# A change to a kernel

A Trainium2 kernel in raw Bass. Each change is traced through the code before it is run; then its result is given, and at the end why.

## The inputs

From the reference program:

~~~python
kernel_name = 'mk_seq_preln_d1_jaxref_r8_549cf1'
_drawn_inputs = setup_inputs
def setup_inputs(seed: int=0):
    np.random.seed(seed)
    _w = jnp.asarray
    def _L0_attn_setup():
        import jax, jax.numpy as jnp
        import numpy as np
        EPS = 1e-05
        HEADS = 16
        DIM_HEAD = 64
        SCALE = DIM_HEAD ** (-0.5)
        def _layernorm(x, g, b):
            mu = jnp.mean(x, axis=-1, keepdims=True)
            var = jnp.var(x, axis=-1, keepdims=True)
            return (x - mu) * jax.lax.rsqrt(var + EPS) * g + b
        key = jax.random.key(seed)
        ks = jax.random.split(key, 4)
        b, n, dim = (2, 256, 128)
        inner = HEADS * DIM_HEAD
        x = jax.random.normal(ks[0], (b, n, dim), dtype=jnp.float32)
        Wq = jax.random.normal(ks[1], (dim, inner), dtype=jnp.float32) * dim ** (-0.5)
        Wkv = jax.random.normal(ks[2], (dim, 2 * DIM_HEAD), dtype=jnp.float32) * dim ** (-0.5)
        Wo = jax.random.normal(ks[3], (inner, dim), dtype=jnp.float32) * inner ** (-0.5)
        return {'x': x, 'ln1_g': jnp.ones((dim,), jnp.float32), 'ln1_b': jnp.zeros((dim,), jnp.float32), 'Wq': Wq, 'Wkv': Wkv, 'Wo': Wo, 'ln2_g': jnp.ones((dim,), jnp.float32), 'ln2_b': jnp.zeros((dim,), jnp.float32)}
    _L0_attn_in = _L0_attn_setup()
    def _L0_ffn_setup():
        import jax, jax.numpy as jnp
        import numpy as np
        H = 128
        F = 512
        E = 8
        TOP_K = 2
        B, S = (1, 256)
        key = jax.random.key(seed)
        k0, k1, k2, k3 = jax.random.split(key, 4)
        hidden_states = jax.random.normal(k0, (B, S, H), dtype=jnp.float32)
        gate_w = jax.random.normal(k1, (E, H), dtype=jnp.float32) * 0.02
        gate_up_w = jax.random.normal(k2, (E, 2 * F, H), dtype=jnp.float32) * 0.02
        down_w = jax.random.normal(k3, (E, H, F), dtype=jnp.float32) * 0.02
        return {'hidden_states': hidden_states, 'gate_w': gate_w, 'gate_up_w': gate_up_w, 'down_w': down_w}
    _L0_ffn_in = _L0_ffn_setup()
    _d = {'L0_attn_x': _L0_attn_in['x'], 'L0_attn_ln1_g': _L0_attn_in['ln1_g'], 'L0_attn_ln1_b': _L0_attn_in['ln1_b'], 'L0_attn_Wq': _L0_attn_in['Wq'], 'L0_attn_Wkv': _L0_attn_in['Wkv'], 'L0_attn_Wo': _L0_attn_in['Wo'], 'L0_attn_ln2_g': _L0_attn_in['ln2_g'], 'L0_attn_ln2_b': _L0_attn_in['ln2_b'], 'L0_ffn_gate_w': _L0_ffn_in['gate_w'], 'L0_ffn_gate_up_w': _L0_ffn_in['gate_up_w'], 'L0_ffn_down_w': _L0_ffn_in['down_w']}
    _x0 = _d['L0_attn_x']
    _d['L0_attn_x'] = jax.random.normal(jax.random.fold_in(jax.random.key(seed), 1), (4, 512, 128), dtype=_x0.dtype)
    del _x0
    return _d
def setup_inputs(seed=0):
    import zlib
    import numpy as np
    out = dict(_drawn_inputs(seed))
    spreads = {'L0_attn_ln1_g': (1.0, 0.2),
     'L0_attn_ln1_b': (0.0, 0.1),
     'L0_attn_ln2_g': (1.0, 0.2),
     'L0_attn_ln2_b': (0.0, 0.1)}
    factors = {'L0_ffn_gate_w': 8.0, 'L0_ffn_gate_up_w': 8.0, 'L0_ffn_down_w': 8.0}
    for name, (base, spread) in spreads.items():
        noise = np.random.default_rng([zlib.crc32(name.encode()), seed]).standard_normal(out[name].shape)
        drawn = base * np.exp(spread * noise) if base else spread * noise
        out[name] = jnp.asarray(drawn.astype(out[name].dtype))
    for name, factor in factors.items():
        out[name] = (out[name] * factor).astype(out[name].dtype)
    return out
~~~

## The kernel

This version passes the check below. Parts that the changes do not touch are left out, as marked.

~~~python
from contextlib import ExitStack
import concourse.bass as bass
from concourse import mybir
F32 = mybir.dt.float32
F32R = mybir.dt.float32r
ALU = mybir.AluOpType
ACT = mybir.ActivationFunctionType
AX_X = mybir.AxisListType.X
P = 128
HEADS = 16
DH = 64
EPS = 1e-5
UH = 8
# ... lines 14 to 19 stand in the diff
    slots, lead = UH * JT, MAX_LEAD
    placed = []
    def place(slot, order, kind, u, a):
        placed.append((slot, order, (kind, u, a)))
    for n, kind in enumerate(IN_STEPS):
        place(-1000 + n, 0, kind, 0, 0)
        for b in range(1, units // 2):
            place(2 * slots * (b - 1) + IN_AT[n], 4, kind, b, 0)
    for n, kind in enumerate(AFTER_STEPS):
        for b in range(units // 2 - 1):
            place(2 * slots * (b + 1) + AFTER_AT[n], 4, kind, b, 0)
# ... lines 31 to 37 stand in the diff
    for n in range(units * slots):
        u, a = divmod(n, slots)
        place(n, 0, "EXP", u, a)
        place(n - 16 - lead, 1, "MAX", u, a)
    for group in range(2 * units):
# ... lines 43 to 62 stand in the diff
    T = NB * S
    TPB = S // P
    E = gate_wT.shape[1]
    F = gate_upT.shape[2] // 2
    FC = F // P
    UNITS = NB * HEADS // UH
    PAIRS = HEADS // 2
    SCALE = float(DH) ** -0.5
    assert D == P and S == 4 * P and JT == TPB and UNITS == 2 * NB
    x_t = x.rearrange("b (t p) d -> b p t d", p=P)
    out_t = out.rearrange("b (t p) d -> b p t d", p=P)
    combine_rows = nc.dram_tensor("combine_rows", [E, T], F32).ap()
    steps = attention_schedule(UNITS)
    last_unit = UNITS - 1
    with ExitStack() as whole:
        def sb(stack, name, shape, dt=F32):
            return stack.enter_context(nc.sbuf_tensor(name, shape, dt))
        def ps(stack, name, shape):
            return stack.enter_context(nc.psum_tensor(name, shape, F32))
        def sem(name):
            return whole.enter_context(nc.semaphore(name))
# ... lines 84 to 86 left out
        moments = sb(whole, "moments", [P, TPB, 2])
        var_eps = sb(whole, "var_eps", [P, TPB])
        rstd = sb(whole, "rstd", [P, TPB])
        x1 = sb(whole, "x1", [P, NB * TPB, P])
        yT = sb(whole, "yT", [P, S])
        z = sb(whole, "z", [P, TPB, P])
        x3 = sb(whole, "x3", [P, TPB, P])
        x3T = sb(whole, "x3T", [P, T])
        g2 = sb(whole, "g2", [P, P])
        b2 = sb(whole, "b2", [P, P])
        gw = sb(whole, "gw", [P, E])
        tri = sb(whole, "tri", [P, E, E])
        most = sb(whole, "most", [P, TPB])
        over = sb(whole, "over", [P, TPB])
        pr = sb(whole, "pr", [P, TPB, E])
        cmp = sb(whole, "cmp", [P, TPB, E, E])
        eqs = sb(whole, "eqs", [P, TPB, E, E])
# ... lines 104 to 109 stand in the diff
        consts2_in = sem("consts2_in")
        ln_stats = sem("ln_stats")
        ln_rstd = sem("ln_rstd")
        dve_own = sem("dve_own")
        pool_own = sem("pool_own")
        y_ready = sem("y_ready")
        y_turned = sem("y_turned")
        z_ready = sem("z_ready")
        y_normed = sem("y_normed")
        y_added = sem("y_added")
        x3_ready = sem("x3_ready")
        x3_turned = sem("x3_turned")
        x3T_ready = sem("x3T_ready")
        logit_mm = sem("logit_mm")
        logit_less = sem("logit_less")
        prob_exp = sem("prob_exp")
        comb_ready = sem("comb_ready")
# ... lines 127 to 132 stand in the diff
            count["dve"] += 1
            dve.wait_ge(dve_own, count["dve"])
        def link_pool(pool, ins):
            ins.then_inc(pool_own, 1)
            count["pool"] += 1
            pool.wait_ge(pool_own, count["pool"])
        def ln_moments(dve, tile):
            for t in range(TPB):
                last = nc.vector.bn_stats(stats[:, t, :], tile[:, t, :])
            link(dve, last)
            for t in range(TPB):
                last = nc.vector.bn_aggr(moments[:, t, :], stats[:, t, :])
            last.then_inc(ln_stats, 1)
# ... lines 146 to 150 left out
        def ln_apply(dve, dst, src):
            count["ln"] += 1
            dve.wait_ge(ln_rstd, count["ln"])
            for t in range(TPB):
                last = nc.vector.tensor_scalar(dst[:, t, :], src[:, t, :], moments[:, t, 0:1], rstd[:, t:t + 1],
# ... lines 156 to 160 left out
        def after_tensor(pe, kind, b, bank):
            if kind == "YT":
                pe.wait_ge(y_ready, b + 1)
                for t in range(TPB):
                    last = nc.tensor.transpose(bank[:, t * P:(t + 1) * P], yT[:, t * P:(t + 1) * P], ident[:, :])
                last.then_inc(y_turned, 1)
            if kind == "X3T":
                pe.wait_ge(x3_ready, b + 1)
                for t in range(TPB):
                    last = nc.tensor.transpose(bank[:, t * P:(t + 1) * P], x3[:, t, :], ident[:, :])
                last.then_inc(x3_turned, 1)
            if kind == "LOGIT":
# ... lines 173 to 175 left out
                for t in range(TPB):
                    last = nc.tensor.matmul(bank[:, t * E:(t + 1) * E], x3T[:, b * S + t * P:b * S + (t + 1) * P],
                                            gw[:, :], start=True, stop=True)
                last.then_inc(logit_mm, 1)
            if kind == "ROWS":
                pe.wait_ge(comb_ready, b + 1)
                for t in range(TPB):
                    last = nc.tensor.transpose(bank[0:E, t * P:(t + 1) * P], comb[:, t, :], ident[:, :])
                last.then_inc(comb_turned, 1)
        def after_scalar(act, kind, b, bank):
# ... lines 186 to 192 left out
            if kind == "CHOOSE0":
                act.wait_ge(logit_less, b + 1)
                nc.scalar.activation(pr[:, :, :], pr[:, :, :], ACT.Exp).then_inc(prob_exp, 1)
            if kind == "ROWS":
# ... lines 197 to 199 left out
                nc.scalar.activation(combT[:, :], bank[0:E, :], ACT.Copy).then_inc(combT_ready, 1)
# ... lines 201 to 213 left out
        def after_vector(dve, kind, b, bank):
# ... lines 215 to 220 left out
            if kind == "XSTAT":
                dve.wait_ge(y_added, b + 1)
                ln_moments(dve, tiles)
            if kind == "XNORM":
# ... lines 225 to 227 left out
            if kind == "CHOOSE0":
                logits = bank[:, 0:TPB * E].rearrange("p (t e) -> p t e", e=E)
                dve.wait_ge(logit_mm, b + 1)
                link(dve, nc.vector.tensor_reduce(most[:, :], logits, AX_X, ALU.max))
                nc.vector.tensor_tensor(pr[:, :, :], logits, most[:, :].unsqueeze(2).broadcast_to([P, TPB, E]),
                                        ALU.subtract).then_inc(logit_less, 1)
            if kind == "CHOOSE1":
                dve.wait_ge(prob_exp, b + 1)
                link(dve, nc.vector.tensor_reduce(most[:, :], pr[:, :, :], AX_X, ALU.add))
# ... lines 237 to 252 stand in the diff
                link(dve, nc.vector.reciprocal(over[:, :], most[:, :]))
                if b >= 1:
                    dve.wait_ge(comb_turned, b)
# ... lines 256 to 261 stand in the diff
                sp.dma_start(combine_rows[:, b * S:(b + 1) * S], combT[:, :]).then_inc(rows_out, 16)
        with ExitStack() as att:
            gcol = sb(att, "gcol", [P, 1])
            bcol = sb(att, "bcol", [P, 1])
            xn = x3
            xnT = z[:, :, :].rearrange("p t d -> p (t d)")
            xh = sb(att, "xh", [P, 2, S], F32R)
            xl = sb(att, "xl", [P, 2, S], F32R)
            khh = sb(att, "khh", [P, 2, S], F32R)
            kly = sb(att, "kly", [P, 2, S], F32R)
            v = sb(att, "v", [P, 2, TPB, DH])
            wqh = sb(att, "wqh", [P, HEADS * DH], F32R)
            wql = sb(att, "wql", [P, HEADS * DH], F32R)
            wkh = sb(att, "wkh", [P, P], F32R)
            wkl = sb(att, "wkl", [P, P], F32R)
            wvh = sb(att, "wvh", [P, DH], F32R)
# ... lines 278 to 291 stand in the diff
            raw = sb(att, "raw", [P, RAW_SLOTS, S])
            ao = sb(att, "ao", [P, S])
            rinv = ao
            aoh = sb(att, "aoh", [P, 2, S], F32R)
            aol = sb(att, "aol", [P, 2, S], F32R)
# ... lines 297 to 299 left out
            wv_raw = prob[:, 1, 0, P:P + DH]
            hs_raw = prob[:, 1, 1, :].rearrange("p (u n) -> p u n", n=P)
            q_ps = ps(att, "q_ps", [P, S])
            max_ps = ps(att, "max_ps", [P, 2, S])
            s_ps = ps(att, "s_ps", [P, 2, S])
            pv_ps = ps(att, "pv_ps", [P, S])
            sum_ps = ps(att, "sum_ps", [P, S])
            y_ps = ps(att, "y_ps", [P, S])
            names = """wkv_in wq_in wo_in ones_set wkv_split wq_split wo_split headsel_set
                xn_ready x_turned xnT_sb xh_ready xl_ready k_mm kh_ready kl_ready v_mm v_ready
                q_mm q_hi q_lo q_top max_mm max_done shift_mm mrow_ready score_mm exp_done
                pv_mm raw_ready prob_folded head_sum sum_mm recip_done norm_mm ao_ready aoh_ready ao_split
                out_mm""".split()
            (wkv_in, wq_in, wo_in, ones_set, wkv_split, wq_split, wo_split, headsel_set,
             xn_ready, x_turned, xnT_sb, xh_ready, xl_ready, k_mm, kh_ready, kl_ready, v_mm, v_ready,
             q_mm, q_hi, q_lo, q_top, max_mm, max_done, shift_mm, mrow_ready, score_mm, exp_done,
             pv_mm, raw_ready, prob_folded, head_sum, sum_mm, recip_done, norm_mm, ao_ready, aoh_ready, ao_split,
             out_mm) = [sem(n) for n in names]
            mrow_in = [sem(f"mrow_in{n}") for n in range(2)]
            def vector_sums(head):
                return head // UH == last_unit and head % 2 == 1
            gpsimd_heads = [h for h in range(UNITS * UH) if not vector_sums(h)]
            vector_heads = [h for h in range(UNITS * UH) if vector_sums(h)]
            vec_sum = sem("vec_sum")
            def sums_done(eng, heads):
# ... lines 325 to 330 stand in the diff
                sp.dma_start(x1[:, 0:TPB, :], x_t[0]).then_inc(x1_in[0], 16)
                for dst, src in ((ident[:, :], eye), (gcol[:, :], ln1_g.rearrange("(p o) -> p o", o=1)),
                                 (bcol[:, :], ln1_b.rearrange("(p o) -> p o", o=1)),
                                 (hs_raw, head_rows), (sumsel[:, :, :], sum_rows)):
                    sp.dma_start(dst, src).then_inc(consts_in, 16)
                sp.dma_start(wk_raw[:, 0:DH], wkv[:, 0:DH]).then_inc(wkv_in, 16)
                sp.dma_start(wk_raw[:, DH:P], wkv[:, 0:DH]).then_inc(wkv_in, 16)
                sp.dma_start(wv_raw, wkv[:, DH:2 * DH]).then_inc(wkv_in, 16)
                sp.dma_start(wq_raw, wq).then_inc(wq_in, 16)
                sp.dma_start(wo_raw, wo.rearrange("(c p) n -> p c n", p=P)).then_inc(wo_in, 16)
                for b in range(1, NB):
                    sp.dma_start(x1[:, b * TPB:(b + 1) * TPB, :], x_t[b]).then_inc(x1_in[b], 16)
                for dst, src in ((g2[:, :], ln2_g.partition_broadcast(P)), (b2[:, :], ln2_b.partition_broadcast(P)),
                                 (gw[:, :], gate_wT), (tri[:, :, :], lower)):
                    sp.dma_start(dst, src).then_inc(consts2_in, 16)
                for kind, u, a in steps:
# ... lines 347 to 359 stand in the diff
                nc.gpsimd.memset(minus_half[:, :], -0.5).then_inc(half_set, 1)
                pool.wait_ge(half_set, 1)
                def split(raw_ap, high, low, done):
                    link_pool(pool, nc.gpsimd.tensor_scalar(high, raw_ap, 1.0, 1.0, ALU.mult, ALU.mult))
                    nc.gpsimd.tensor_tensor(low, raw_ap, high.bitcast(F32), ALU.subtract).then_inc(done, 1)
                for kind, u, a in steps:
                    if kind in ("STAT0", "STAT1"):
                        ln_rsqrt(pool)
                    if kind == "STAT1" and u == 0:
# ... lines 369 to 371 left out
                        pool.wait_ge(wq_in, 16)
                        for c in range(2):
                            half = slice(c * S, (c + 1) * S)
                            split(wq_raw[:, half], wqh[:, half], wql[:, half], wq_split)
# ... lines 376 to 383 stand in the diff
                            nc.gpsimd.tensor_scalar(headsel[:, :, :], hs_raw, 1.0, 1.0, ALU.mult,
                                                    ALU.mult).then_inc(headsel_set, 1)
                            pool.wait_ge(wo_in, 16)
                            split(wo_raw, woh[:, :, :], wol[:, :, :], wo_split)
                    if kind == "EXP" and a % JT == JT - 1:
                        head = u * UH + a // JT
                        if not vector_sums(head):
                            done = gpsimd_heads.index(head)
                            pool.wait_ge(exp_done, (head + 1) * JT)
# ... lines 393 to 397 left out
                            if head >= SUM_SLOTS:
                                pool.wait_ge(sum_mm, (head - SUM_SLOTS) // 4 + 1)
# ... lines 400 to 408 left out
            def _(dve):
                nc.vector.memset(kly[DH:DH + 2, :, :].bitcast(F32), 1.0).then_inc(ones_set, 1)
                for kind, u, a in steps:
# ... lines 412 to 423 left out
                    if kind == "XT":
# ... lines 425 to 430 left out
                        nc.vector.tensor_scalar(xnT[:, :], q_ps[:, :], gcol[:, :], bcol[:, :], ALU.mult,
                                                ALU.add).then_inc(xnT_sb, 1)
                    if kind == "KL":
                        dve.wait_ge(kh_ready, b + 1)
                        nc.vector.tensor_tensor(kly[0:DH, b % 2, :], q_ps[0:DH, :], khh[0:DH, b % 2, :].bitcast(F32),
                                                ALU.subtract).then_inc(kl_ready, 1)
                    if kind == "VC":
                        dve.wait_ge(v_mm, b + 1)
                        nc.vector.tensor_copy(v[:, b % 2, :, :],
                                              q_ps[:, 0:TPB * DH].rearrange("p (t d) -> p t d", d=DH)
                                              ).then_inc(v_ready, 1)
                    if kind == "QLO":
# ... lines 443 to 450 stand in the diff
                        head, it = divmod(k, JT)
                        group, i = divmod(head, 4)
                        dve.wait_ge(max_mm, k + 1)
                        if i == 0 and it == 0 and group >= 2:
                            dve.wait_ge(shift_mm, group - 1)
                        nc.vector.tensor_reduce(rowmax[:, group % 2, it, i:i + 1], max_ps[:, k % 2, :], AX_X,
                                                ALU.max).then_inc(max_done, 1)
                    if kind == "SHIFT":
                        group = 2 * u + a
                        dve.wait_ge(shift_mm, group + 1)
                        if group >= 1:
                            dve.wait_ge(mrow_in[(group - 1) % 2], 32 * ((group - 1) // 2 + 1))
                        nc.vector.tensor_scalar(mrow[:, 0, :], q_ps[0:4, :], -1.0, None,
                                                ALU.mult).then_inc(mrow_ready, 1)
                        dve.wait_ge(mrow_ready, 2 * group + 1)
                        nc.vector.scalar_tensor_tensor(out=mrow[:, 1, :], in0=q_ps[0:4, :], scalar=-1.0,
                                                       in1=mrow[:, 0, :].bitcast(F32), op0=ALU.mult,
                                                       op1=ALU.subtract).then_inc(mrow_ready, 1)
                    if kind == "EXP" and a % JT == JT - 1 and vector_sums(u * UH + a // JT):
                        head = u * UH + a // JT
                        dve.wait_ge(exp_done, (head + 1) * JT)
                        dve.wait_ge(sum_mm, (head - SUM_SLOTS) // 4 + 1)
                        nc.vector.tensor_reduce(psums[:, head % SUM_SLOTS, :],
# ... lines 474 to 489 stand in the diff
                    if kind == "NORM":
                        k = u * UP + a
                        dve.wait_ge(norm_mm, k + 1)
# ... lines 493 to 500 stand in the diff
                        k = u * UP + a
                        dve.wait_ge(aoh_ready, k + 1)
                        nc.vector.tensor_tensor(aol[:, k % 2, :], ao[:, :], aoh[:, k % 2, :].bitcast(F32),
                                                ALU.subtract).then_inc(ao_split, 1)
                    if kind in AFTER_STEPS:
                        after_vector(dve, kind, b, q_ps)
            @block.scalar
            def _(act):
                for kind, u, a in steps:
                    b = u
                    if kind == "XT":
                        act.wait_ge(xnT_sb, b + 1)
                        if b >= 2:
                            act.wait_ge(q_mm, (b - 1) * PAIRS)
                        nc.scalar.activation(xh[:, b % 2, :], xnT[:, :], ACT.Copy).then_inc(xh_ready, 1)
# ... lines 516 to 527 stand in the diff
                        head, jt = divmod(k, JT)
                        act.wait_ge(score_mm, k + 1)
                        if k == 0:
                            act.wait_ge(wkv_split, 2)
                            act.wait_ge(wq_split, 2)
# ... lines 533 to 540 left out
                        nc.scalar.activation(prob[:, head % 4, jt, :], s_ps[:, k % 2, :], ACT.Exp,
                                             scale=SCALE).then_inc(exp_done, 1)
                    if kind == "RAW":
                        k = u * UP + a
                        act.wait_ge(pv_mm, k + 1)
# ... lines 546 to 552 stand in the diff
                            act.wait_ge(out_mm, k - 1)
                        nc.scalar.activation(aoh[:, k % 2, :], ao[:, :], ACT.Copy).then_inc(aoh_ready, 1)
                    if kind == "OUT" and (u * UP + a) % PAIRS == PAIRS - 1:
                        b = (u * UP + a) // PAIRS
# ... lines 557 to 560 left out
                    if kind in AFTER_STEPS:
                        after_scalar(act, kind, b, q_ps)
            @block.tensor
            def _(pe):
                def product(dst, wh, wl, mh, ml, start, stop):
                    nc.tensor.matmul(dst, wh, mh, start=start, stop=False, skip_group_check=True)
                    nc.tensor.matmul(dst, wl, mh, start=False, stop=False, skip_group_check=True)
                    return nc.tensor.matmul(dst, wh, ml, start=False, stop=stop, skip_group_check=True)
# ... lines 569 to 575 left out
                for kind, u, a in steps:
# ... lines 577 to 581 left out
                    if kind == "XT":
                        pe.wait_ge(xn_ready, u + 1)
                        for t in range(TPB):
                            last = nc.tensor.transpose(q_ps[:, t * P:(t + 1) * P], xn[:, t, :], ident[:, :])
                        last.then_inc(x_turned, 1)
# ... lines 587 to 592 left out
                    if kind == "V":
                        for t in range(TPB):
                            tile = slice(t * P, (t + 1) * P)
                            last = product(q_ps[:, t * DH:(t + 1) * DH], xh[:, u % 2, tile], xl[:, u % 2, tile],
                                           wvh[:, :], wvl[:, :], t == 0, t == TPB - 1)
                        last.then_inc(v_mm, 1)
                    if kind == "Q":
                        c = (u * UP + a) % PAIRS
                        if u == 0 and a == 0:
                            pe.wait_ge(wq_split, 2)
                        wcols = slice(c * P, (c + 1) * P)
                        product(q_ps[:, :], wqh[:, wcols], wql[:, wcols], xh[:, b % 2, :], xl[:, b % 2, :],
                                True, True).then_inc(q_mm, 1)
                    if kind == "MAX":
                        i, it = divmod(a, JT)
                        k = u * UH * JT + a
                        if it == 0:
# ... lines 610 to 616 stand in the diff
                        pe.wait_ge(max_done, (group + 1) * 4 * JT)
                        for t in range(TPB):
                            last = nc.tensor.transpose(q_ps[0:4, t * P:(t + 1) * P], rowmax[:, group % 2, t, :],
                                                       ident[:, :])
                        last.then_inc(shift_mm, 1)
                    if kind == "EXP":
                        k = u * UH * JT + a
                        i, jt = divmod(a, JT)
# ... lines 625 to 627 left out
                            pe.wait_ge(kl_ready, b + 1)
                        if a % (4 * JT) == 0:
                            pe.wait_ge(mrow_in[a // (4 * JT)], 32 * (u + 1))
                        if a % (2 * JT) == 0:
                            pe.wait_ge(q_top, u * UP + i // 2 + 1)
# ... lines 633 to 642 stand in the diff
                        k = u * UP + pair
                        pe.wait_ge(exp_done, k * 2 * JT + JT + jt + 1)
                        if a == 0:
                            pe.wait_ge(v_ready, b + 1)
                        if jt == 0 and k >= 1:
                            pe.wait_ge(raw_ready, k)
                        for hd in range(2):
                            head = 2 * k + hd
                            last = nc.tensor.matmul(pv_ps[DH * hd:DH * hd + DH, :], v[:, b % 2, jt, :],
                                                    prob[:, head % 4, jt, :], start=(jt == 0),
                                                    stop=(jt == JT - 1))
                        if jt == JT - 1:
                            last.then_inc(pv_mm, 1)
                    if kind == "SUM":
                        k = 2 * u + a
# ... lines 658 to 671 stand in the diff
                        nc.tensor.matmul(sum_ps[:, :], headsel[:, a, :], ril[:, :], start=False,
                                         stop=True).then_inc(norm_mm, 1)
                    if kind == "OUT":
                        k = u * UP + a
                        c = k % PAIRS
                        pe.wait_ge(ao_split, k + 1)
                        if c == 0 and b >= 1:
                            pe.wait_ge(y_ready, b)
                        product(y_ps[:, :], woh[:, c, :], wol[:, c, :], aoh[:, k % 2, :], aol[:, k % 2, :],
                                c == 0, c == PAIRS - 1).then_inc(out_mm, 1)
                    if kind in AFTER_STEPS:
                        after_tensor(pe, kind, u, q_ps)
# ... lines 684 to 691 stand in the diff
            wdnl = sb(moe, "wdnl", [P, 2, FC, P], F32R)
            cb = sb(moe, "cb", [P, 4, S])
            xe = sb(moe, "xe", [P, 2, S])
            xeh = sb(moe, "xeh", [P, 2, S], F32R)
            xel = sb(moe, "xel", [P, 2, S], F32R)
            gl = sb(moe, "gl", [P, 2, S])
            ha = sb(moe, "ha", [P, 3, S])
            hh = sb(moe, "hh", [P, 4, S], F32R)
            hl = sb(moe, "hl", [P, 4, S], F32R)
            acc = sb(moe, "acc", [P, T])
            gate_ps = ps(moe, "gate_ps", [P, 2, S])
            up_ps = ps(moe, "up_ps", [P, 2, S])
            down_ps = ps(moe, "down_ps", [P, 2, S])
            turn_ps = [ps(moe, f"turn_ps{n}", [P, S]) for n in range(2)]
            bank = turn_ps[0]
            names = """w_split x3h_ready x3l_ready xe_ready xeh_ready xel_ready gate_mm up_mm gelu_done ha_ready
# ... lines 708 to 721 stand in the diff
                return [kind for kind in AFTER_STEPS if LAST_AFTER_AT[kind] == n]
            def down_done(eng, n):
                eng.wait_ge(down_mm, n + 1)
            block2 = moe.enter_context(nc.Block())
# ... lines 726 to 751 stand in the diff
                    sp.dma_start(out_t[b], x1[:, b * TPB:(b + 1) * TPB, :]).then_inc(out_sent, 16)
                sp.wait_ge(out_sent, 16 * NB)
            @block2.gpsimd
            def _(pool):
                def split_weights(e):
                    for raw_in, raw_ap, high, low in (
                            (gu_in, wgu_raw[:, e % 2, :], wguh[:, e % 2, :], wgul[:, e % 2, :]),
                            (dn_in, wdn_raw[:, e % 2, :, :], wdnh[:, e % 2, :, :], wdnl[:, e % 2, :, :])):
                        pool.wait_ge(raw_in[e % 2], 16 * (e // 2 + 1))
                        if e >= 2:
                            pool.wait_ge(down_mm, (e - 1) * GROUPS * FC)
                        link_pool(pool, nc.gpsimd.tensor_scalar(high, raw_ap, 1.0, 1.0, ALU.mult, ALU.mult))
                        nc.gpsimd.tensor_tensor(low, raw_ap, high.bitcast(F32), ALU.subtract).then_inc(w_split, 1)
                def split_scaled(k):
                    pool.wait_ge(xe_ready, k + 1)
                    if k >= 2:
                        pool.wait_ge(up_mm, (k - 1) * FC)
# ... lines 769 to 784 left out
            def _(dve):
                def scale_x(k):
                    g = k % GROUPS
                    dve.wait_ge(cb_in[k % 4], 16 * (k // 4 + 1))
                    if g == LB:
                        dve.wait_ge(x3T_ready, NB)
# ... lines 791 to 794 left out
                def accumulate(k):
                    e, g = divmod(k, GROUPS)
                    cols = slice(g * S, (g + 1) * S)
                    dve.wait_ge(down_mm, (k + 1) * FC)
                    if e == 0:
                        nc.vector.tensor_copy(acc[:, cols], down_ps[:, k % 2, :]).then_inc(acc_done, 1)
                    else:
                        dve.wait_ge(acc_done, k - GROUPS + 1)
# ... lines 803 to 860 left out
            def _(pe):
# ... lines 862 to 865 left out
                def down(n):
# ... lines 867 to 871 left out
                    product(down_ps[:, k % 2, :], wdnh[:, e % 2, fc, :], wdnl[:, e % 2, fc, :],
                            hh[:, n % 4, :], hl[:, n % 4, :], fc == 0, fc == FC - 1).then_inc(down_mm, 1)
                in_bank = None
                for n in range(NS):
# ... lines 876 to 884 left out
                    if g == 0 and fc == 0:
                        pe.wait_ge(w_split, 2 * (e + 1))
# ... lines 887 to 904 left out
                for b in range(NB):
                    pe.wait_ge(acc_done, (E - 1) * GROUPS + b + 1)
# ... lines 907 to 910 left out
                    for t in range(TPB):
                        last = nc.tensor.transpose(turn_ps[b % 2][:, t * P:(t + 1) * P],
                                                   acc[:, b * S + t * P:b * S + (t + 1) * P], ident[:, :])
                    last.then_inc(acc_turned, 1)
def constants():
    import numpy as np
    eye = np.eye(P, dtype=np.float32)
# ... lines 918 to 924 stand in the diff
    return {"eye": eye, "head_rows": head_rows, "sum_rows": sum_rows, "lower": lower}
def kernel(**inputs):
    import numpy as _np
    import concourse.bacc as _bacc
# ... lines 929 to 934 left out
    data = {
# ... lines 936 to 938 left out
        "gate_wT": turned("L0_ffn_gate_w", 1, 0), "gate_upT": turned("L0_ffn_gate_up_w", 0, 2, 1),
        "downT": turned("L0_ffn_down_w", 0, 2, 1), **constants(),
# ... lines 941 to 950 left out
~~~

## The check

Each version is built for the chip and then run in the instruction-level simulator with its race detector on. The run must end, and the outputs must be finite and agree with the reference within bounds. A version can fail by a data race, a semaphore race, a deadlock, NaN or inf, wrong values, a read of memory that it has not written, or a refusal by the build. The simulator fills memory that was never written with NaN and refuses most reads of bytes that still belong to an earlier tile.

## Change 1, to the kernel above

~~~diff
--- before.py
+++ after.py
@@ -14,6 +14,7 @@
 UP = UH // 2
 JT = 4
 TOP_K = 2
+Q_SLOTS = 12
 SUM_SLOTS = 6
 RAW_SLOTS = 5
 def attention_schedule(units):
@@ -31,7 +32,8 @@
     for pair in range(units * UP):
         u, p = divmod(pair, UP)
         place(8 * pair - 19 - lead, 3, "Q", u, p)
-        place(8 * pair - 18 - lead, 3, "QLO", u, p)
+        place(8 * pair - 18 - lead, 3, "QHI", u, p)
+        place(8 * pair - 18 - lead, 4, "QLO", u, p)
         for jt in range(JT):
             place(8 * pair + PV_AT[jt], 2, "PV", u, p * JT + jt)
         place(8 * pair + PV_AT[-1] + 1, 1, "RAW", u, p)
@@ -43,20 +45,34 @@
         place(16 * group - lead + 1, 3, "SHIFT", group // 2, group % 2)
     for u in range(units):
         after = slots * (u + 1)
-        place(after - 9, 5, "SUM", u, 0)
-        place(after + 5, 5, "SUM", u, 1)
-        for c in range(UP):
-            place(after + 6 + c, 5, "RECIP", u, c)
-            place(after + 12 + 3 * c, 5, "NORM", u, c)
-            place(after + 13 + 3 * c, 5, "LOW", u, c)
-            place(after + 15 + 3 * c, 5, "OUT", u, c)
+        if u < units - 1:
+            place(after - 9, 5, "SUM", u, 0)
+            place(after + 5, 5, "SUM", u, 1)
+            for c in range(UP):
+                place(after + 6 + c, 5, "RECIP", u, c)
+                place(after + 12 + 3 * c, 5, "NORM", u, c)
+                place(after + 13 + 3 * c, 5, "HIGH", u, c)
+                place(after + 14 + 3 * c, 5, "LOW", u, c)
+                place(after + 16 + 3 * c, 5, "OUT", u, c)
+        else:
+            for half, start in enumerate((after - 8, after + 5)):
+                place(start, 6, "SUM", u, half)
+                for c in range(4):
+                    place(start + 1 + c, 6, "RECIP", u, 4 * half + c)
+                for c in range(2):
+                    pair = 2 * half + c
+                    place(start + 6 + c, 6, "NORM", u, pair)
+                    place(start + 7 + c, 6, "HIGH", u, pair)
+                    place(start + 7 + c, 7, "LOW", u, pair)
+                    place(start + 8 + c, 8, "OUT", u, pair)
     return [step for _, _, step in sorted(placed, key=lambda entry: entry[:2])]
 MAX_LEAD = 6
 IN_STEPS = ("STAT0", "APPLY0", "STAT1", "APPLY1", "XT", "XL", "K", "KL", "V", "VC")
-IN_AT = (0, 2, 4, 6, 9, 10, 13, 14, 17, 18)
-AFTER_AT = (26, 27, 29, 33, 35, 37, 41, 42, 44, 50)
+IN_AT = (0, 2, 4, 6, 12, 13, 17, 18, 20, 21)
+AFTER_AT = (28, 29, 31, 38, 40, 44, 49, 50, 51, 52, 53, 54, 57)
 PV_AT = (6, 8, 10, 12)
-AFTER_STEPS = ("YT", "YSTAT", "YADD", "XSTAT", "XNORM", "X3T", "LOGIT", "CHOOSE0", "CHOOSE1", "ROWS")
+AFTER_STEPS = ("YT", "YSTAT", "YADD", "XSTAT", "XNORM", "X3T", "LOGIT", "CHOOSE0", "CHOOSE1", "CHOOSE2",
+               "CHOOSE3", "CHOOSE4", "ROWS")
 def kernel_body(nc, x, ln1_g, ln1_b, wq, wkv, wo, ln2_g, ln2_b, gate_wT, gate_upT, downT,
                               eye, head_rows, sum_rows, lower, out):
     NB, S, D = x.shape
@@ -104,6 +120,8 @@
         cnt = sb(whole, "cnt", [P, TPB, E])
         comb = sb(whole, "comb", [P, TPB, E])
         combT = sb(whole, "combT", [E, S])
+        wgu_raw = sb(whole, "wgu_raw", [P, 2, 2 * F])
+        wdn_raw = sb(whole, "wdn_raw", [P, 2, FC, P])
         half_set = sem("half_set")
         x1_in = [sem(f"x1_in{b}") for b in range(NB)]
         consts_in = sem("consts_in")
@@ -127,6 +145,8 @@
         comb_turned = sem("comb_turned")
         combT_ready = sem("combT_ready")
         rows_out = sem("rows_out")
+        gu_in = [sem(f"gu_in{n}") for n in range(2)]
+        dn_in = [sem(f"dn_in{n}") for n in range(2)]
         count = {"dve": 0, "pool": 0, "ln": 0, "ln_pool": 0}
         def link(dve, ins):
             ins.then_inc(dve_own, 1)
@@ -237,16 +257,17 @@
                 link(dve, nc.vector.reciprocal(over[:, :], most[:, :]))
                 link(dve, nc.vector.tensor_tensor(pr[:, :, :], pr[:, :, :],
                                                   over[:, :].unsqueeze(2).broadcast_to([P, TPB, E]), ALU.mult))
-                for t in range(TPB):
-                    other = pr[:, t, :].unsqueeze(1).broadcast_to([P, E, E])
-                    this = pr[:, t, :].unsqueeze(2).broadcast_to([P, E, E])
-                    nc.vector.tensor_tensor(cmp[:, t], other, this, ALU.is_gt)
-                    last = nc.vector.tensor_tensor(eqs[:, t], other, this, ALU.is_equal)
-                link(dve, last)
+            if kind == "CHOOSE2":
+                other = pr[:, :, :].unsqueeze(2).broadcast_to([P, TPB, E, E])
+                this = pr[:, :, :].unsqueeze(3).broadcast_to([P, TPB, E, E])
+                nc.vector.tensor_tensor(cmp[:, :, :, :], other, this, ALU.is_gt)
+                link(dve, nc.vector.tensor_tensor(eqs[:, :, :, :], other, this, ALU.is_equal))
                 link(dve, nc.vector.tensor_tensor(eqs[:, :, :, :], eqs[:, :, :, :],
                                                   tri[:, :, :].unsqueeze(1).broadcast_to([P, TPB, E, E]), ALU.mult))
+            if kind == "CHOOSE3":
                 link(dve, nc.vector.tensor_tensor(cmp[:, :, :, :], cmp[:, :, :, :], eqs[:, :, :, :], ALU.add))
                 link(dve, nc.vector.tensor_reduce(cnt[:, :, :], cmp[:, :, :, :], AX_X, ALU.add))
+            if kind == "CHOOSE4":
                 link(dve, nc.vector.tensor_scalar(cnt[:, :, :], cnt[:, :, :], TOP_K - 0.5, None, ALU.is_lt))
                 link(dve, nc.vector.tensor_tensor(pr[:, :, :], pr[:, :, :], cnt[:, :, :], ALU.mult))
                 link(dve, nc.vector.tensor_reduce(most[:, :], pr[:, :, :], AX_X, ALU.add))
@@ -256,6 +277,9 @@
                 nc.vector.tensor_tensor(comb[:, :, :], pr[:, :, :],
                                         over[:, :].unsqueeze(2).broadcast_to([P, TPB, E]),
                                         ALU.mult).then_inc(comb_ready, 1)
+        def load_expert(sp, e):
+            sp.dma_start(wgu_raw[:, e % 2, :], gate_upT[e]).then_inc(gu_in[e % 2], 16)
+            sp.dma_start(wdn_raw[:, e % 2, :, :], downT[e].rearrange("(c p) n -> p c n", p=P)).then_inc(dn_in[e % 2], 16)
         def after_sync(sp, kind, b):
             if kind == "ROWS":
                 sp.wait_ge(combT_ready, b + 1)
@@ -278,14 +302,14 @@
             wvl = sb(att, "wvl", [P, DH], F32R)
             woh = sb(att, "woh", [P, PAIRS, P], F32R)
             wol = sb(att, "wol", [P, PAIRS, P], F32R)
-            q_hl = sb(att, "q_hl", [P, 2, UH, S], F32R)
-            q_hm = sb(att, "q_hm", [P, 2, UH, S], F32R)
+            q_hl = sb(att, "q_hl", [P, Q_SLOTS, S], F32R)
+            q_hm = sb(att, "q_hm", [P, Q_SLOTS, S], F32R)
             rowmax = sb(att, "rowmax", [P, 2, TPB, 4])
             mrow = sb(att, "mrow", [4, 2, S], F32R)
             prob = sb(att, "prob", [P, 4, JT, S])
             fold = sb(att, "fold", [P, 2, S])
             psums = sb(att, "psums", [P, SUM_SLOTS, S])
-            sumsel = sb(att, "sumsel", [P, 2, 32])
+            sumsel = sb(att, "sumsel", [P, 3, 32])
             headsel = sb(att, "headsel", [P, UP, P], F32R)
             rih = sb(att, "rih", [P, S], F32R)
             ril = sb(att, "ril", [P, S], F32R)
@@ -325,6 +349,8 @@
                 eng.wait_ge(head_sum, sum(h < heads for h in gpsimd_heads))
                 if any(h < heads for h in vector_heads):
                     eng.wait_ge(vec_sum, sum(h < heads for h in vector_heads))
+            def recips(u, pair):
+                return u + 1 + (u == last_unit and pair >= 2)
             block = att.enter_context(nc.Block())
             @block.sync
             def _(sp):
@@ -347,13 +373,17 @@
                     if kind == "SHIFT":
                         group = 2 * u + a
                         sp.wait_ge(mrow_ready, 2 * (group + 1))
-                        if u >= 2:
-                            sp.wait_ge(score_mm, (group - 3) * 4 * JT)
+                        if group >= 3:
+                            sp.wait_ge(score_mm, (group - 2) * 4 * JT)
+                        slot = 4 * group % Q_SLOTS
                         for part in range(2):
-                            sp.dma_start(q_hm[DH + part:DH + part + 1, u % 2, 4 * a:4 * a + 4, :].bitcast(F32),
+                            sp.dma_start(q_hm[DH + part:DH + part + 1, slot:slot + 4, :].bitcast(F32),
                                          mrow[:, part, :].bitcast(F32)).then_inc(mrow_in[a], 16)
                     if kind in AFTER_STEPS:
                         after_sync(sp, kind, u)
+                    if kind == "V" and u == NB - 1:
+                        for e in range(2):
+                            load_expert(sp, e)
                 sp.wait_ge(rows_out, 16 * (NB - 1))
             @block.gpsimd
             def _(pool):
@@ -376,8 +406,8 @@
                     if kind == "Q":
                         k = u * UP + a
                         pool.wait_ge(q_hi, 2 * (k + 1))
-                        pair = slice(2 * a, 2 * a + 2)
-                        nc.gpsimd.tensor_scalar(q_hm[0:DH, u % 2, pair, :], q_hl[0:DH, u % 2, pair, :].bitcast(F32),
+                        slots = slice(2 * k % Q_SLOTS, 2 * k % Q_SLOTS + 2)
+                        nc.gpsimd.tensor_scalar(q_hm[0:DH, slots, :], q_hl[0:DH, slots, :].bitcast(F32),
                                                 1.0, 1.0, ALU.mult, ALU.mult).then_inc(q_top, 1)
                         if k == 0:
                             pool.wait_ge(consts_in, 80)
@@ -443,8 +473,8 @@
                         for hd in range(2):
                             h = 2 * (u * UP + a) + hd
                             dve.wait_ge(q_hi, h + 1)
-                            nc.vector.tensor_tensor(q_hl[DH:P, u % 2, 2 * a + hd, :], q_ps[DH * hd:DH * hd + DH, :],
-                                                    q_hl[0:DH, u % 2, 2 * a + hd, :].bitcast(F32),
+                            nc.vector.tensor_tensor(q_hl[DH:P, h % Q_SLOTS, :], q_ps[DH * hd:DH * hd + DH, :],
+                                                    q_hl[0:DH, h % Q_SLOTS, :].bitcast(F32),
                                                     ALU.subtract).then_inc(q_lo, 1)
                     if kind == "MAX":
                         k = u * UH * JT + a
@@ -474,16 +504,16 @@
                                                 prob[:, head % 4, :, :].rearrange("p j s -> p s j"), AX_X,
                                                 ALU.add).then_inc(vec_sum, 1)
                     if kind == "RECIP":
-                        quarter = slice(a * P, (a + 1) * P)
-                        if a == 0:
-                            dve.wait_ge(sum_mm, 2 * (u + 1))
+                        half, n = divmod(a, 4)
+                        quarter = slice(n * P, (n + 1) * P)
+                        if n == 0:
+                            dve.wait_ge(sum_mm, 2 * u + half + 1 if u == last_unit else 2 * (u + 1))
                             if u >= 1:
-                                dve.wait_ge(aoh_ready, u * UP)
-                                dve.wait_ge(ao_split, u * UP)
+                                dve.wait_ge(ao_split, u * UP + 2 * half)
                         link(dve, nc.vector.reciprocal(rinv[:, quarter], sum_ps[:, quarter]))
-                        if a == 3:
+                        if n == 3:
                             if u >= 1:
-                                dve.wait_ge(norm_mm, u * UP)
+                                dve.wait_ge(norm_mm, u * UP + 2 * half)
                             link(dve, nc.vector.tensor_copy(rih[:, :], rinv[:, :]))
                             nc.vector.tensor_tensor(ril[:, :], rinv[:, :], rih[:, :].bitcast(F32),
                                                     ALU.subtract).then_inc(recip_done, 1)
@@ -493,8 +523,7 @@
                         dve.wait_ge(raw_ready, k + 1)
                         if a >= 1:
                             dve.wait_ge(ao_split, k)
-                        else:
-                            dve.wait_ge(recip_done, u + 1)
+                        dve.wait_ge(recip_done, recips(u, a))
                         nc.vector.tensor_tensor(ao[:, :], sum_ps[:, :], raw[:, k % RAW_SLOTS, :],
                                                 ALU.mult).then_inc(ao_ready, 1)
                     if kind == "LOW":
@@ -516,12 +545,13 @@
                     if kind == "K":
                         act.wait_ge(k_mm, b + 1)
                         nc.scalar.activation(khh[:, b % 2, :], q_ps[:, :], ACT.Copy).then_inc(kh_ready, 1)
-                    if kind == "Q":
-                        act.wait_ge(q_mm, u * UP + a + 1)
-                        if u >= 2:
-                            act.wait_ge(score_mm, ((u - 2) * UH + 2 * a + 2) * JT)
+                    if kind == "QHI":
+                        k = u * UP + a
+                        act.wait_ge(q_mm, k + 1)
+                        if 2 * k >= Q_SLOTS:
+                            act.wait_ge(score_mm, (2 * k + 2 - Q_SLOTS) * JT)
                         for hd in range(2):
-                            nc.scalar.activation(q_hl[0:DH, u % 2, 2 * a + hd, :], q_ps[DH * hd:DH * hd + DH, :],
+                            nc.scalar.activation(q_hl[0:DH, (2 * k + hd) % Q_SLOTS, :], q_ps[DH * hd:DH * hd + DH, :],
                                                  ACT.Copy).then_inc(q_hi, 1)
                     if kind == "EXP":
                         k = u * UH * JT + a
@@ -546,7 +576,7 @@
                         if k >= RAW_SLOTS:
                             act.wait_ge(ao_ready, k - RAW_SLOTS + 1)
                         nc.scalar.activation(raw[:, k % RAW_SLOTS, :], pv_ps[:, :], ACT.Copy).then_inc(raw_ready, 1)
-                    if kind == "NORM":
+                    if kind == "HIGH":
                         k = u * UP + a
                         act.wait_ge(ao_ready, k + 1)
                         if k >= 2:
@@ -610,7 +640,7 @@
                             pe.wait_ge(q_lo, u * UH + i + 1)
                         if k >= 2:
                             pe.wait_ge(max_done, k - 1)
-                        nc.tensor.matmul(max_ps[:, k % 2, :], q_hl[:, u % 2, i, it * P:(it + 1) * P],
+                        nc.tensor.matmul(max_ps[:, k % 2, :], q_hl[:, k // JT % Q_SLOTS, it * P:(it + 1) * P],
                                          khh[:, b % 2, :], start=True, stop=True).then_inc(max_mm, 1)
                     if kind == "SHIFT":
                         group = 2 * u + a
@@ -633,10 +663,11 @@
                         if k >= 2:
                             pe.wait_ge(exp_done, k - 1)
                         keys = slice(jt * P, (jt + 1) * P)
-                        nc.tensor.matmul(s_ps[:, k % 2, :], khh[:, b % 2, keys], q_hl[:, u % 2, i, :],
+                        slot = k // JT % Q_SLOTS
+                        nc.tensor.matmul(s_ps[:, k % 2, :], khh[:, b % 2, keys], q_hl[:, slot, :],
                                          start=True, stop=False)
                         nc.tensor.matmul(s_ps[:, k % 2, :], kly[0:DH + 2, b % 2, keys],
-                                         q_hm[0:DH + 2, u % 2, i, :],
+                                         q_hm[0:DH + 2, slot, :],
                                          start=False, stop=True).then_inc(score_mm, 1)
                     if kind == "PV":
                         pair, jt = divmod(a, JT)
@@ -658,14 +689,18 @@
                         sums_done(pe, 4 * (k + 1))
                         if a == 0 and u >= 1:
                             pe.wait_ge(ao_ready, u * UP)
+                        if a == 1 and u == last_unit:
+                            pe.wait_ge(ao_ready, u * UP + 2)
                         for i in range(4):
-                            last = nc.tensor.matmul(sum_ps[32 * i:32 * i + 32, :], sumsel[:, a, :],
-                                                    psums[:, (4 * k + i) % SUM_SLOTS, :], start=(a == 0),
-                                                    stop=(a == 1), skip_group_check=True)
+                            last = nc.tensor.matmul(sum_ps[32 * i:32 * i + 32, :],
+                                                    sumsel[:, 2 if u == last_unit else a, :],
+                                                    psums[:, (4 * k + i) % SUM_SLOTS, :],
+                                                    start=(a == 0 or u == last_unit),
+                                                    stop=(a == 1 or u == last_unit), skip_group_check=True)
                         last.then_inc(sum_mm, 1)
                     if kind == "NORM":
                         k = u * UP + a
-                        pe.wait_ge(recip_done, u + 1)
+                        pe.wait_ge(recip_done, recips(u, a))
                         if k >= 1:
                             pe.wait_ge(ao_ready, k)
                         nc.tensor.matmul(sum_ps[:, :], headsel[:, a, :], rih[:, :], start=True, stop=False)
@@ -684,8 +719,6 @@
         with ExitStack() as moe:
             x3h = sb(moe, "x3h", [P, T], F32R)
             x3l = sb(moe, "x3l", [P, T], F32R)
-            wgu_raw = sb(moe, "wgu_raw", [P, 2, 2 * F])
-            wdn_raw = sb(moe, "wdn_raw", [P, 2, FC, P])
             wguh = sb(moe, "wguh", [P, 2, 2 * F], F32R)
             wgul = sb(moe, "wgul", [P, 2, 2 * F], F32R)
             wdnh = sb(moe, "wdnh", [P, 2, FC, P], F32R)
@@ -708,14 +741,12 @@
                 hh_ready hl_ready down_mm acc_done acc_turned out_ready out_sent""".split()
             (w_split, x3h_ready, x3l_ready, xe_ready, xeh_ready, xel_ready, gate_mm, up_mm, gelu_done, ha_ready,
              hh_ready, hl_ready, down_mm, acc_done, acc_turned, out_ready, out_sent) = [sem(n) for n in names]
-            gu_in = [sem(f"gu_in{n}") for n in range(2)]
-            dn_in = [sem(f"dn_in{n}") for n in range(2)]
             cb_in = [sem(f"cb_in{n}") for n in range(4)]
             GROUPS = NB
             KS = E * GROUPS
             NS = KS * FC
             LB = NB - 1
-            LAST_AFTER_AT = dict(zip(AFTER_STEPS, (0, 0, 1, 2, 3, 5, 6, 6, 8, 10)))
+            LAST_AFTER_AT = dict(zip(AFTER_STEPS, (0, 0, 1, 2, 3, 5, 6, 6, 8, 8, 9, 9, 10)))
             SPLIT_AT = {0: 0, 2: 1, 6: 2, 7: 3}
             DOWN_LAG = 3
             def after_steps(n):
@@ -726,26 +757,21 @@
             @block2.sync
             def _(sp):
                 def weights(e):
-                    if e >= 2:
-                        sp.wait_ge(w_split, 2 * (e - 1))
-                    sp.dma_start(wgu_raw[:, e % 2, :], gate_upT[e]).then_inc(gu_in[e % 2], 16)
-                    sp.dma_start(wdn_raw[:, e % 2, :, :],
-                                 downT[e].rearrange("(c p) n -> p c n", p=P)).then_inc(dn_in[e % 2], 16)
+                    sp.wait_ge(w_split, 2 * (e - 1))
+                    load_expert(sp, e)
                 def combine(k):
                     e, g = divmod(k, GROUPS)
                     if k >= 4:
                         sp.wait_ge(xe_ready, k - 3)
                     sp.dma_start(cb[:, k % 4, :],
                                  combine_rows[e, g * S:(g + 1) * S].partition_broadcast(P)).then_inc(cb_in[k % 4], 16)
-                weights(0)
                 for k in range(LB):
                     combine(k)
-                weights(1)
                 after_sync(sp, "ROWS", LB)
                 sp.wait_ge(rows_out, 16 * NB)
                 for k in range(LB, KS):
                     combine(k)
-                    if k % GROUPS == 0 and k // GROUPS + 1 < E:
+                    if k % GROUPS == 0 and 2 <= k // GROUPS + 1 < E:
                         weights(k // GROUPS + 1)
                 for b in range(NB):
                     sp.wait_ge(out_ready, b + 1)
@@ -918,7 +944,7 @@
     head_rows = np.zeros((P, UP, P), np.float32)
     for i in range(UH):
         head_rows[32 * (i % 4) + i // 4, i // 2, DH * (i % 2):DH * (i % 2) + DH] = 1.0
-    sum_rows = np.ones((P, 2, 32), np.float32)
+    sum_rows = np.ones((P, 3, 32), np.float32)
     sum_rows[:, 0, 1] = 0.0
     sum_rows[:, 1, 0] = 0.0
     lower = np.ascontiguousarray(np.broadcast_to(np.tril(np.ones((8, 8), np.float32), -1), (P, 8, 8)))
~~~

### Trace

1. The hunks in the diff's order.
   - Constants: `Q_SLOTS = 12` is added.
   - Schedule: ACT's half of Q becomes "QHI". The last unit's tail gets its own SUM, RECIP, NORM, HIGH, LOW and OUT slots. `IN_AT` and `AFTER_AT` move, and CHOOSE1 splits into CHOOSE1 to CHOOSE4.
   - `wgu_raw` and `wdn_raw` move to the outer stack, and the lines that make `gu_in` and `dn_in` move up with them.
   - `after_vector`: the comparisons become two 4-D operations spread over the new kinds.
   - `load_expert` is added.
   - `q_hl` and `q_hm` become 12-slot rings, and `sumsel` gets a third plane.
   - `recips` is added. SP's SHIFT wait and slot change, and SP loads two experts at V.
   - Pool, DVE, ACT and PE index the rings by head modulo 12.
   - RECIP works by halves, NORM always waits on `recip_done`, and ACT's cast moves from NORM to HIGH. SUM gets last-unit flags and a wait.
   - Second block: the raw tensors leave, `LAST_AFTER_AT` has 13 entries, and the expert loads are trimmed.
   - `sum_rows` gets three planes.

2. Ring reuse. Can QHI overwrite a query that PE still reads? At k = 6 the slots are 0 and 1, and the wait is `score_mm` at (12 + 2 - 12) * 4 = 8, which is heads 0 and 1 complete. At k = 31 it is (64 - 12) * 4 = 208, so heads 0 to 51; heads 62 and 63 reuse the slots of heads 50 and 51. The scores follow their own MAX on PE and need `q_top`, so the Pool and DVE reads of the old slot are behind that count as well. `act.wait_ge(score_mm, (2 * k + 2 - Q_SLOTS) * JT)` closes it.

3. Shift rows. Group 3 goes to slot 4 * 3 % 12 = 0 and waits for `score_mm` 16, which is group 0 done. Group 15 goes to slot 0 and waits for 208, which is groups 0 to 12. Group g overwrites group g - 3, so the count is exact. SHIFT stands at slot 16g - 5 and group g - 3 scores up to slot 16g - 33, so no cycle arises here.

4. Does delaying QHI stall Pool's Q step? Q is at 8k - 25, while QHI and QLO are at 8k - 24 with orders 3 and 4. Pool waits `q_hi` 2(k + 1). ACT's work between those two places is EXP, which depends on earlier heads. MAX of head 2k starts at 8k - 22, behind QLO. Nothing circular shows in the printed lines.

5. `q_ps` sharing by position modulo 8. Q to QLO spans 7 to 0, and SHIFT is at 3. XT 12, K 17 to KL 18, V 20 to VC 21, YT 28, X3T 44, LOGIT 49 to CHOOSE0 50 and ROWS 57 fall between those spans. PE's bank-release waits are in left-out lines and are not judged.

6. Space. The raw tensors add 8 KiB + 4 KiB to the outer stack. Each ring falls from 32 KiB to 24 KiB, so attention loses 16 KiB and gains 128 bytes for `sumsel`. The attention total shrinks, and the second block's total is unchanged.

7. Expert loads. SP issues experts 0 and 1 at V of batch 3 into tensors that have no earlier user. Pool waits `gu_in[e % 2]` at 16 for both. Expert 2 is loaded at k = 4 behind `w_split` 2. The new condition `2 <= k // GROUPS + 1 < E` keeps experts 2 to 7, each loaded once.

8. CHOOSE split. `pr` viewed as [P, TPB, E, E] gives the same operands as the former per-t loop. `link` separates the dependent operations. The comparison `cmp` has no wait of its own, but `link` on the following `eqs` leaves `cmp` to be read only two linked operations later, in CHOOSE3.

9. Last-unit sums. u = 7 and after = 256. The halves start at 248 and 261. `sumsel[:, 2, :]` is all ones, so each 32-row block holds one head's sum in every row; the rows that `headsel` picks are valid for either half. `start` is true for both halves. The second SUM waits `ao_ready` 30. `recip_done` reaches 8 after the first half and 9 after the second, which matches `recips(7, a)`.

10. RECIP's dropped `aoh_ready` wait. For u = 7, half 0, DVE waits `ao_split` 28. LOW 27 itself waited `aoh_ready` 28, so ACT's read of `ao` is over. The remaining line covers the removed one.

11. Order of NORM, HIGH and LOW in the last unit. Half 0 has start = 248.
    - c = 0: NORM (254, 6), HIGH (255, 6), LOW (255, 7), OUT (256, 8).
    - c = 1: NORM (255, 6), HIGH (256, 6), LOW (256, 7), OUT (257, 8).

    The list is sorted on `entry[:2]`. At slot 255 the order is therefore HIGH c = 0, NORM c = 1, then LOW c = 0. Does DVE tolerate NORM 29 before LOW 28?

12. DVE's queue there, with k = 7 * 4 + a. NORM a = 0 has k = 28, skips the `ao_split` wait, and writes `ao` after `recip_done` 8. NORM a = 1 has k = 29 and runs `if a >= 1: dve.wait_ge(ao_split, k)`, that is `ao_split` at 29.

    The printed increment of `ao_split` is LOW's `ALU.subtract).then_inc(ao_split, 1)`, also on DVE, once per pair. Units 0 to 6 give 28. The 29th comes from LOW k = 28, which the sort places after NORM k = 29 on the same engine. DVE waits at 29 for an instruction behind that wait in its own stream.

13. Could another engine raise the count? ACT's HIGH increments `aoh_ready`, PE's OUT increments `out_mm`, and Pool's printed lines do not touch `ao_split`. PE's NORM 29 only needs `ao_ready` 29 and goes through, so `norm_mm` 30 arrives, but DVE still holds. PE's OUT 28 waits `ao_split` 29 and stops too. The Trainium skill's architecture page gives each engine its own instruction stream and program counter, so LOW cannot be reached around the wait. The second half repeats the pattern at slot 268 with `ao_split` 31.

14. The same question for the other units. There, NORM is at after + 12 + 3c, LOW at after + 14 + 3c and the next NORM at after + 15 + 3c. LOW precedes the next NORM, so units 0 to 6 run.

15. Weighing. The rings, the sums and the expert loads hold in the printed lines. The fault met is DVE's wait for `ao_split` 29 ahead of its own LOW 28, which holds on every schedule because it lies in one engine's program order. It turns up late in the attention block, before any output is written. The forecast is a hang.

Verdict before the run: it deadlocks (chance of passing: 3 in 100).

### Result

The version deadlocked.

~~~text
DeadlockException: Deadlock detected!
simulate(): machine quiescent with 33 timeline(s) still parked — deadlock:
  Core 0: DVE waits for an instruction of its own.
  Core 0: DVE is stuck at I-2055 (EventSemaphore, ju
~~~

## Trying a fix

Steps 11 and 12 found it: the cut message's DVE, stuck at EventSemaphore I-2055 awaiting its own instruction, likely stands at NORM 29 before LOW 28. NORM must sort behind the previous LOW at that slot; one order key mends both halves and keeps the wait.

~~~diff
--- before.py
+++ after.py
@@ -62,5 +62,5 @@
                 for c in range(2):
                     pair = 2 * half + c
-                    place(start + 6 + c, 6, "NORM", u, pair)
+                    place(start + 6 + c, 8, "NORM", u, pair)
                     place(start + 7 + c, 6, "HIGH", u, pair)
                     place(start + 7 + c, 7, "LOW", u, pair)
~~~

Slot 255 becomes HIGH 28, LOW 28, NORM 29, so `ao_split` 29 is raised before DVE waits for it; slot 268 likewise gives 31. PE's NORM 29 still needs only `ao_ready` 29, from NORM 28 at slot 254, and precedes OUT 28 at slot 256. No count or space changes. The risk is the second block, which the hang hid: its later CHOOSE positions meet left-out lines. That risk is the smaller. Chance of passing: 88 in 100.

The patched version passed the check.

The patched version passes, so DVE's own wait was the fault and the second block hid none; the patched version was not run on a chip. The patch cures it and gives up nothing printed: no step but the previous pair's LOW has a key between NORM's old and new places at these slots. "needs only `ao_ready` 29" is false: PE's NORM also waits for `recip_done`, here 8, which the first half's RECIP supplies.

## Why change 1 failed

The rule comes from the code: DVE executes `steps` in sorted order, so a wait cannot be met by an increment issued behind it on DVE. Before the change, LOW at after + 13 + 3c preceded the next NORM at after + 15 + 3c.

A chip would likely hang too: the Trainium skill's page on hangs lists unsatisfiable semaphore waits.

The trace in hindsight. Steps 11 and 12 decided it. Step 13 rightly rules out other engines in the printed lines, but its "only needs `ao_ready` 29" is not exact: PE's NORM waits for `recip_done` 8 as well. That count is reached before DVE stops, so the verdict stands. Step 1's "spread over the new kinds" is wrong of the two comparisons: both stand in CHOOSE2, and only the work that follows them runs on into CHOOSE3 and CHOOSE4.

Step 5 left the release of `q_ps` to left-out lines, and step 13 spoke of Pool's printed lines only. The patched version moves NORM alone and passes, so in the simulator the rings, `q_ps` spans, sums and expert loads hold. It does not settle them for a chip.

To carry over. When a schedule change moves software-pipelined steps, sort the keys by hand and check that each increment that an engine's wait needs from that same engine precedes the wait, here LOW of one pair before NORM of the next.
